# Edge product accumulated in one PSUM half, with the residual steps, the step semaphore and the row buffers reworked to match

A Trainium2 kernel in raw Bass, reviewed for correctness before it was run.

## The reference

~~~python
import numpy as np
import jax
import jax.numpy as jnp
def _softmax(x, axis=-1):
    return jax.nn.softmax(x, axis=axis)
def _gelu(x):
    return jax.nn.gelu(x, approximate=True)
def _silu(x):
    return jax.nn.silu(x)
def _sigmoid(x):
    return jax.nn.sigmoid(x)
def _layernorm(x, axis=-1, eps=1e-05):
    m = jnp.mean(x, axis=axis, keepdims=True)
    v = jnp.var(x, axis=axis, keepdims=True)
    return (x - m) / jnp.sqrt(v + eps)
def _scatter_add(tgt, idx, src, axis=0):
    return tgt.at[idx].add(src)
def _segment_sum(src, seg, n):
    return jax.ops.segment_sum(src, seg, n)
kernel_name = 'mk_adj_resnorm_d1_adj_r2_c579a3'
def setup_inputs(seed: int=0):
    np.random.seed(seed)
    _w = jnp.asarray
    def _rec_inputs():
        import jax
        import jax.numpy as jnp
        _gk = jax.random.key(seed)
        x = -0.0002928 + 1 * jax.random.normal(jax.random.fold_in(_gk, 1), (4096, 256), jnp.float32)
        _a = jax.random.bernoulli(jax.random.fold_in(_gk, 2), 0.00195312, (4096, 4096))
        _a = jnp.logical_or(_a, jnp.swapaxes(_a, -1, -2))
        _a = jnp.logical_or(_a, jnp.eye(4096, dtype=bool))
        _af = _a.astype(jnp.float32)
        _af = _af * jax.random.uniform(jax.random.fold_in(_gk, 3), (4096, 4096), jnp.float32, 0.05, 5.41998)
        adj = _af
        return (x, adj)
    x, adj = _rec_inputs()
    def _L0_gnn_setup():
        import jax, jax.numpy as jnp
        import numpy as np
        N = 4096
        D = 256
        EPS = 1e-12
        key = jax.random.key(seed)
        k1, k2 = jax.random.split(key)
        cur = jax.random.normal(k1, (N, D), dtype=jnp.float32)
        incidence_m = jax.random.normal(k2, (N, N), dtype=jnp.float32)
        return {'cur': cur, 'incidence_m': incidence_m}
    _L0_gnn_all = _L0_gnn_setup()
    _L0_gnn_in = {k: v for k, v in _L0_gnn_all.items() if k in ()}
    del _L0_gnn_all
    return {'x': x, 'adj': adj}
def reference(x, adj):
    import jax
    import jax.numpy as jnp
    def _L0_gnn_ref(cur, incidence_m):
        import jax, jax.numpy as jnp
        import numpy as np
        N = 4096
        D = 256
        EPS = 1e-12
        mask = incidence_m > 0
        head = jax.lax.stop_gradient(mask.astype(incidence_m.dtype))
        head = head / jnp.maximum(jnp.sqrt(jnp.sum(head * head, axis=-1, keepdims=True)), EPS)
        inc = incidence_m + head
        edge_fea = inc @ cur
        edge_degree = jnp.sum(inc, axis=-1, keepdims=True)
        return edge_fea / edge_degree
    x = _layernorm(x + _L0_gnn_ref(x, adj), axis=-1)
    return x
_drawn_inputs = setup_inputs
def setup_inputs(seed=0):
    import zlib
    import numpy as np
    out = dict(_drawn_inputs(seed))
    spreads = {}
    factors = {}
    for name, (base, spread) in spreads.items():
        noise = np.random.default_rng([zlib.crc32(name.encode()), seed]).standard_normal(out[name].shape)
        drawn = base * np.exp(spread * noise) if base else spread * noise
        out[name] = jnp.asarray(drawn.astype(out[name].dtype))
    for name, factor in factors.items():
        out[name] = (out[name] * factor).astype(out[name].dtype)
    return out
~~~

## The kernel before

This version passed the check below.

~~~python
import concourse.bass as bass
from concourse import mybir
from contextlib import ExitStack
def gnn_resnorm_kernel(nc: bass.Bass, x: bass.AP, adj: bass.AP, out: bass.AP):
    fp32 = mybir.dt.float32
    fp32r = mybir.dt.float32r
    bf16 = mybir.dt.bfloat16
    ALU = mybir.AluOpType
    ACT = mybir.ActivationFunctionType
    P = 128
    N, D = x.shape
    TILES = N // P
    SQ = 32
    G = P // SQ
    COLS = N // G
    B = COLS // SQ
    NATIVE = 6
    SPLIT = B - NATIVE
    EPS = 1e-5
    SIGN_SCALE = 2.0 ** 60
    SIGN_BIAS = -2.0 ** -90
    SLOT = 16 * G
    adj_v = adj.rearrange("(t q r) (g c) -> t g r q c", q=G, r=SQ, g=G)
    x_v = x.rearrange("(g b j) d -> g j b d", g=G, j=SQ)
    x_rows = x.rearrange("(t p) d -> t p d", p=P)
    out_rows = out.rearrange("(t p) d -> t p d", p=P)
    ctx = ExitStack()
    with ctx:
        def sb(name, shape, dt):
            return ctx.enter_context(nc.sbuf_tensor(name, shape, dt))
        def pb(name, shape, dt):
            return ctx.enter_context(nc.psum_tensor(name, shape, dt))
        def sem(name):
            return ctx.enter_context(nc.semaphore(name))
        raw = sb("raw", [P, 2, G, COLS], fp32)
        inc = sb("inc", [P, G, COLS], fp32)
        incT = sb("incT", [P, 2, B, G, SQ], fp32)
        inc_hi = sb("inc_hi", [P, 2, SPLIT, G, SQ], fp32r)
        inc_lo = sb("inc_lo", [P, 2, SPLIT, G, SQ], fp32r)
        x_split = sb("x_split", [P, SPLIT, 2, D], fp32r)
        x_native = sb("x_native", [P, NATIVE, D], fp32)
        rows = sb("rows", [P, max(7, SPLIT - B // 2), D], fp32)
        xres = rows[:, 0:2, :]
        sign_out = sb("sign_out", [P, COLS], bf16)
        part_sums = sb("part_sums", [P, 2, 2, G], fp32)
        count = sb("count", [P, 2, G], fp32)
        norm = sb("norm", [P, 2, G], fp32)
        half = sb("half", [P, G], fp32)
        minus_half = sb("minus_half", [P, 1], fp32)
        sign_bias = sb("sign_bias", [P, 1], fp32)
        table_load = sb("table_load", [P, 1], fp32)
        quad_sum = sb("quad_sum", [P, P], fp32)
        own_quarter = sb("own_quarter", [P, G], fp32)
        deg_pick = sb("deg_pick", [P, G], fp32)
        deg = sb("deg", [P, 1], fp32)
        rdeg = sb("rdeg", [P, 1], fp32)
        y_main = rows[:, 2, :]
        y = rows[:, 3:5, :]
        stats = sb("stats", [P, 6], fp32)
        stats_seen = sb("stats_seen", [P, 1], fp32)
        mean_var = sb("mean_var", [P, 2, 2], fp32)
        var_eps = sb("var_eps", [P, 2], fp32)
        rstd = sb("rstd", [P, 2], fp32)
        result = rows[:, 5:7, :]
        scaled = [pb(f"scaled{i}", [P, COLS], fp32) for i in range(2)]
        edge = [pb(f"edge{i}", [P, 512], fp32) for i in range(2)]
        sums = [pb(f"sums{i}", [P, 512], fp32) for i in range(2)]
        raw_in = [[sem(f"raw_in{s}{k}") for k in range(G)] for s in range(2)]
        x_in = [sem(f"x_in{i}") for i in range(2)]
        x_native_in = sem("x_native_in")
        x_hi_ready = sem("x_hi_ready")
        x_hi_pool_ready = sem("x_hi_pool_ready")
        x_lo_pool_ready = sem("x_lo_pool_ready")
        x_lo_ready = sem("x_lo_ready")
        xres_in = [sem(f"xres_in{s}") for s in range(2)]
        consts_ready = sem("consts_ready")
        const_step = sem("const_step")
        signs_ready = sem("signs_ready")
        summed = sem("summed")
        count_ready = sem("count_ready")
        norm_ready = sem("norm_ready")
        scaled_ready = sem("scaled_ready")
        inc_ready = sem("inc_ready")
        incT_ready = sem("incT_ready")
        hi_ready = sem("hi_ready")
        hi_pool_ready = sem("hi_pool_ready")
        lo_ready = sem("lo_ready")
        lo_dve_ready = sem("lo_dve_ready")
        native_done = sem("native_done")
        edge_ready = sem("edge_ready")
        dve_step = sem("dve_step")
        y_ready = sem("y_ready")
        var_ready = sem("var_ready")
        rstd_ready = sem("rstd_ready")
        result_ready = sem("result_ready")
        stored = [sem(f"stored{s}") for s in range(2)]
        block = ctx.enter_context(nc.Block())
        PAIRS = TILES // 2
        X_AT = [0, B // 4, B // 2, SPLIT]
        ACT_HI = [0, 3]
        POOL_HI = [1, 2]
        STEPS = 5
        def x_stage(c):
            if c < 2:
                half_buf = incT[:, 1, :, :, :].rearrange("p b q j -> p (b q j)")[:, X_AT[c] * D:X_AT[c + 1] * D]
            else:
                return rows[:, 0:SPLIT - B // 2, :]
            return half_buf.rearrange("p (b d) -> p b d", d=D)
        def x_part(c, h):
            return x_split[:, X_AT[c]:X_AT[c + 1], h, :]
        def hi_of(s, q):
            return inc_hi[:, s, :, q, :]
        @block.sync
        def _(sp):
            def load_quarter(t, s, k, reuse):
                if reuse:
                    sp.wait_ge(inc_ready, G * t - 2 * G + k + 1)
                sp.dma_start(raw[:, s, k, :],
                                 adj_v[t, :, :, k, :]).then_inc(raw_in[s][k], 16)
            def load_residual(t, s, reuse):
                if reuse:
                    sp.wait_ge(y_ready, t - 1)
                sp.dma_start(xres[:, s, :], x_rows[t]).then_inc(xres_in[s], 16)
            def store(t, s):
                sp.wait_ge(result_ready, t + 1)
                sp.dma_start(out_rows[t], result[:, s, :]).then_inc(stored[s], 16)
            for k in range(G):
                load_quarter(0, 0, k, False)
            for g in range(G):
                sp.dma_start(incT[SQ * g:SQ * (g + 1), 1, :, :, :].rearrange("p b q j -> p (b q j)"),
                             x_v[g, :, 0:X_AT[2], :]).then_inc(x_in[0], 16)
            for g in range(G):
                sp.dma_start(x_native[SQ * g:SQ * (g + 1), :, :], x_v[g, :, SPLIT:B, :]).then_inc(x_native_in, 16)
            for k in range(G):
                load_quarter(1, 1, k, False)
            for g in range(G):
                sp.dma_start(rows[SQ * g:SQ * (g + 1), 0:SPLIT - B // 2, :], x_v[g, :, X_AT[2]:SPLIT, :]).then_inc(x_in[1], 16)
            for s in range(2):
                for k in range(G):
                    load_quarter(2 + s, s, k, True)
                sp.wait_ge(x_lo_pool_ready, 2)
                load_residual(s, s, False)
            with sp.Fori(2, PAIRS) as u:
                for s in range(2):
                    t = 2 * u + s
                    for k in range(G):
                        load_quarter(t, s, k, True)
                    store(t - 4, s)
                    load_residual(t - 2, s, True)
            for s in range(2):
                store(TILES - 4 + s, s)
                load_residual(TILES - 2 + s, s, True)
            for s in range(2):
                store(TILES - 2 + s, s)
            for s in range(2):
                sp.wait_ge(stored[s], 16 * PAIRS)
        @block.scalar
        def _(act):
            def sign_quarter(t, s, u, q, first=False, reuse=True):
                act.wait_ge(raw_in[s][q], (u + 1) * 16)
                if not first:
                    act.wait_ge(signs_ready, G * t + q)
                if q == 0 and reuse:
                    act.wait_ge(summed, t - 1)
                nc.scalar.activation(sign_out[:, :], raw[:, s, q, :], ACT.Sign, scale=SIGN_SCALE,
                                     bias=sign_bias[:, 0:1], accum_out=part_sums[:, s, 1, q:q + 1]).then_inc(signs_ready, 1)
            def scale_quarter(t, s, q, reuse):
                if q == 0:
                    act.wait_ge(norm_ready, t + 1)
                if reuse or q >= 2:
                    act.wait_ge(inc_ready, G * t + q - 1)
                nc.scalar.mul(scaled[q % 2][:, :], raw[:, s, q, :], norm[:, s, q:q + 1]).then_inc(scaled_ready, 1)
            def round_quarter(t, s, q, reuse):
                if reuse:
                    act.wait_ge(edge_ready, t - 1)
                act.wait_ge(incT_ready, G * t + q + 1)
                nc.scalar.copy(hi_of(s, q), incT[:, s, 0:SPLIT, q, :]).then_inc(hi_ready, 1)
            act.wait_ge(consts_ready, 1)
            nc.scalar.activation(table_load[:, :], sign_bias[:, :], ACT.Sign)
            def tile(t, s, u, signs1=True, signs2=True):
                scale_quarter(t, s, 2, True)
                if signs1:
                    sign_quarter(t + 1, 1 - s, u + s, 2)
                    sign_quarter(t + 1, 1 - s, u + s, 3)
                round_quarter(t, s, 0, True)
                scale_quarter(t, s, 3, True)
                if signs2:
                    sign_quarter(t + 2, s, u + 1, 0)
                if signs1:
                    scale_quarter(t + 1, 1 - s, 0, True)
                if signs2:
                    sign_quarter(t + 2, s, u + 1, 1)
                if signs1:
                    scale_quarter(t + 1, 1 - s, 1, True)
                round_quarter(t, s, 3, True)
            for q in range(G):
                sign_quarter(0, 0, 0, q, first=(q == 0), reuse=False)
            def split_x_hi(c):
                act.wait_ge(x_in[c // 2], SLOT)
                nc.scalar.copy(x_part(c, 0), x_stage(c)).then_inc(x_hi_ready, 1)
            scale_quarter(0, 0, 0, False)
            scale_quarter(0, 0, 1, False)
            scale_quarter(0, 0, 2, False)
            scale_quarter(0, 0, 3, False)
            round_quarter(0, 0, 0, False)
            split_x_hi(1)
            for q in range(3):
                sign_quarter(1, 1, 0, q, reuse=False)
            round_quarter(0, 0, 3, False)
            sign_quarter(1, 1, 0, 3, reuse=False)
            split_x_hi(2)
            scale_quarter(1, 1, 0, True)
            scale_quarter(1, 1, 1, True)
            sign_quarter(2, 0, 1, 0)
            scale_quarter(1, 1, 2, True)
            scale_quarter(1, 1, 3, True)
            sign_quarter(2, 0, 1, 1)
            round_quarter(1, 1, 0, False)
            sign_quarter(2, 0, 1, 2)
            sign_quarter(2, 0, 1, 3)
            round_quarter(1, 1, 3, False)
            scale_quarter(2, 0, 0, True)
            scale_quarter(2, 0, 1, True)
            sign_quarter(3, 1, 1, 0)
            sign_quarter(3, 1, 1, 1)
            with act.Fori(1, PAIRS - 1) as u:
                tile(2 * u, 0, u)
                tile(2 * u + 1, 1, u)
            tile(TILES - 2, 0, PAIRS - 1, signs2=False)
            tile(TILES - 1, 1, PAIRS - 1, signs1=False, signs2=False)
        @block.gpsimd
        def _(pool):
            nc.gpsimd.memset(quad_sum[:, :], 0.0).then_inc(const_step, 1)
            nc.gpsimd.memset(half[:, :], 0.5)
            nc.gpsimd.memset(minus_half[:, :], -0.5)
            nc.gpsimd.memset(sign_bias[:, :], SIGN_BIAS)
            nc.gpsimd.memset(own_quarter[:, :], 0.0).then_inc(const_step, 1)
            pool.wait_ge(const_step, 2)
            for g in range(G):
                v = quad_sum[:, :].rearrange("p (g j) -> p g j", g=G)
                nc.gpsimd.affine_select(out=v, in_=v, compare_op=ALU.not_equal, fill=0.5, base=-SQ * g,
                                        pattern=[[0, G], [-1, SQ]], channel_multiplier=1).then_inc(const_step, 1)
                pool.wait_ge(const_step, 3 + g)
            for g in range(G):
                last = nc.gpsimd.memset(own_quarter[SQ * g:SQ * (g + 1), g:g + 1], 2.0)
            last.then_inc(consts_ready, 1)
            def norm_of(t, s):
                pool.wait_ge(count_ready, t + 1)
                nc.gpsimd.tensor_tensor(norm[:, s, :], count[:, s, :], half[:, :], ALU.pow).then_inc(norm_ready, 1)
            def rstd_of(t, s):
                pool.wait_ge(var_ready, t + 1)
                nc.gpsimd.tensor_tensor(rstd[:, s:s + 1], var_eps[:, s:s + 1], minus_half[:, :],
                                        ALU.pow).then_inc(rstd_ready, 1)
            def low_quarter(t, s, q, reuse=False, behind=None, also=0):
                if reuse:
                    pool.wait_ge(edge_ready, t - 1)
                if behind is not None:
                    pool.wait_ge(incT_ready, G * t + behind + 1)
                if q in ACT_HI:
                    pool.wait_ge(hi_ready, len(ACT_HI) * t + ACT_HI.index(q) + 1)
                else:
                    pool.wait_ge(hi_pool_ready, len(POOL_HI) * t + POOL_HI.index(q) + 1)
                nc.gpsimd.tensor_tensor(inc_lo[:, s, :, q, :], incT[:, s, 0:SPLIT, q, :], hi_of(s, q).bitcast(fp32),
                                        ALU.subtract).then_inc(lo_ready, 1 + also)
            def round_quarter(t, s, q):
                nc.gpsimd.tensor_scalar(hi_of(s, q), incT[:, s, 0:SPLIT, q, :], 1.0, 1.0,
                                        ALU.mult, ALU.mult).then_inc(hi_pool_ready, 1)
            norm_of(0, 0)
            pool.wait_ge(x_in[0], SLOT)
            nc.gpsimd.tensor_scalar(x_part(0, 0), x_stage(0), 1.0, 1.0, ALU.mult, ALU.mult).then_inc(x_hi_pool_ready, 1)
            pool.wait_ge(x_hi_pool_ready, 1)
            nc.gpsimd.tensor_tensor(x_part(0, 1), x_stage(0), x_part(0, 0).bitcast(fp32),
                                    ALU.subtract).then_inc(x_lo_pool_ready, 1)
            def tile(t, s, reuse=True, more=True):
                if more and reuse:
                    norm_of(t + 1, 1 - s)
                low_quarter(t, s, 0, reuse, behind=1)
                round_quarter(t, s, 1)
                if not reuse:
                    norm_of(t + 1, 1 - s)
                if reuse:
                    rstd_of(t - 2, s)
                low_quarter(t, s, 1, behind=2)
                round_quarter(t, s, 2)
                low_quarter(t, s, 2)
                low_quarter(t, s, 3)
            low_quarter(0, 0, 0, behind=2)
            round_quarter(0, 0, 1)
            round_quarter(0, 0, 2)
            low_quarter(0, 0, 1, also=2)
            norm_of(1, 1)
            pool.wait_ge(x_hi_ready, 2)
            nc.gpsimd.tensor_tensor(x_part(2, 1), x_stage(2), x_part(2, 0).bitcast(fp32),
                                    ALU.subtract).then_inc(x_lo_pool_ready, 1)
            tile(1, 1, reuse=False)
            with pool.Fori(1, PAIRS - 1) as u:
                tile(2 * u, 0)
                tile(2 * u + 1, 1)
            tile(TILES - 2, 0)
            tile(TILES - 1, 1, more=False)
            for s in range(2):
                rstd_of(TILES - 2 + s, s)
        @block.vector
        def _(dve):
            def split_x_lo(c):
                dve.wait_ge(x_hi_ready, 1)
                nc.vector.tensor_tensor(x_part(c, 1), x_stage(c), x_part(c, 0).bitcast(fp32),
                                        ALU.subtract).then_inc(x_lo_ready, 1)
            def low_quarter(t, s, q):
                if q in ACT_HI:
                    dve.wait_ge(hi_ready, ACT_HI.index(q) + 1)
                else:
                    dve.wait_ge(hi_pool_ready, POOL_HI.index(q) + 1)
                nc.vector.tensor_tensor(inc_lo[:, s, :, q, :], incT[:, s, 0:SPLIT, q, :], hi_of(s, q).bitcast(fp32),
                                        ALU.subtract).then_inc(lo_dve_ready, 1)
            def count_of(t, s):
                dve.wait_ge(summed, t + 1)
                nc.vector.tensor_scalar(count[:, s, :], sums[s][:, G:2 * G], float(N // 2), 1.0,
                                        ALU.add, ALU.max).then_inc(count_ready, 1)
            def inc_quarter(t, s, q, reuse, reuse_deg):
                if reuse:
                    dve.wait_ge(incT_ready, G * t - G + q + 1)
                if reuse_deg and q == 0:
                    dve.wait_ge(summed, t + 1)
                dve.wait_ge(scaled_ready, G * t + q + 1)
                nc.vector.scalar_tensor_tensor(inc[:, q, :], raw[:, s, q, :], 0.0, scaled[q % 2][:, :],
                                               ALU.is_gt, ALU.add,
                                               accum_out=part_sums[:, s, 0, q:q + 1]).then_inc(inc_ready, 1)
            def transpose_quarter(t, s, q, reuse):
                if reuse and q == 0:
                    dve.wait_ge(lo_ready, G * t - G)
                    dve.wait_ge(native_done, t - 1)
                dve.wait_ge(inc_ready, G * t + q + 1)
                nc.vector.transpose(incT[:, s, :, q, :],
                                    inc[:, q, :].rearrange("p (b j) -> p b j", j=SQ)).then_inc(incT_ready, 1)
            def residual(t, s, u):
                def step(ins, k):
                    ins.then_inc(dve_step, 1)
                def after(k):
                    dve.wait_ge(dve_step, STEPS * t + k)
                dve.wait_ge(summed, t + 3)
                step(nc.vector.scalar_tensor_tensor(deg_pick[:, :], sums[s][:, 0:G], 1.0, own_quarter[:, :],
                                                    ALU.mult, ALU.mult, accum_out=deg[:, :]), 1)
                yield
                after(1)
                step(nc.vector.reciprocal(rdeg[:, :], deg[:, :]), 2)
                yield
                dve.wait_ge(edge_ready, t + 1)
                dve.wait_ge(xres_in[s], 16 * (u + 1))
                after(2)
                step(nc.vector.scalar_tensor_tensor(y_main[:, :], edge[s][:, D:2 * D], rdeg[:, :], xres[:, s, :],
                                                    ALU.mult, ALU.add), 3)
                yield
                after(3)
                nc.vector.scalar_tensor_tensor(y[:, s, :], edge[s][:, 0:D], rdeg[:, :], y_main[:, :],
                                               ALU.mult, ALU.add).then_inc(y_ready, 1)
                yield
                dve.wait_ge(y_ready, t + 1)
                step(nc.vector.bn_stats(stats[:, :], y[:, s, :]), 4)
                yield
                after(4)
                nc.vector.tensor_copy(stats_seen[:, :], stats[:, 0:1])
                step(nc.vector.bn_aggr(mean_var[:, s, :], stats[:, :]), 5)
                yield
                after(5)
                nc.vector.tensor_scalar(var_eps[:, s:s + 1], mean_var[:, s, 1:2], EPS, None,
                                        ALU.add).then_inc(var_ready, 1)
                yield
            def normalise(t, s, u, reuse):
                dve.wait_ge(rstd_ready, t + 1)
                if reuse:
                    dve.wait_ge(stored[s], 16 * u)
                nc.vector.tensor_scalar(result[:, s, :], y[:, s, :], mean_var[:, s, 0:1], rstd[:, s:s + 1],
                                        ALU.subtract, ALU.mult).then_inc(result_ready, 1)
            def tile(t, s, u, reuse=True, before=True, reuse_slot=True, norm_before=True, reuse_result=True,
                     more=True, x_chunk=None):
                steps = residual(t - 2, s, u - 1) if before else iter(())
                inc_quarter(t, s, 0, reuse, before)
                next(steps, None)
                if norm_before:
                    normalise(t - 3, 1 - s, u - 2 + s, reuse_result)
                inc_quarter(t, s, 1, reuse, before)
                next(steps, None)
                if x_chunk == 2:
                    dve.wait_ge(x_lo_pool_ready, 1)
                    dve.wait_ge(x_lo_ready, 1)
                transpose_quarter(t, s, 0, reuse_slot)
                next(steps, None)
                inc_quarter(t, s, 2, reuse, before)
                next(steps, None)
                if more and x_chunk is None:
                    count_of(t + 1, 1 - s)
                transpose_quarter(t, s, 1, reuse_slot)
                next(steps, None)
                inc_quarter(t, s, 3, reuse, before)
                next(steps, None)
                transpose_quarter(t, s, 2, reuse_slot)
                next(steps, None)
                transpose_quarter(t, s, 3, reuse_slot)
                if x_chunk == 2:
                    count_of(t + 1, 1 - s)
                if x_chunk == 1:
                    low_quarter(t, s, 2)
                    low_quarter(t, s, 3)
                    count_of(t + 1, 1 - s)
                    split_x_lo(1)
            count_of(0, 0)
            tile(0, 0, 0, reuse=False, before=False, reuse_slot=False, norm_before=False, x_chunk=1)
            tile(1, 1, 0, before=False, reuse_slot=False, norm_before=False, x_chunk=2)
            tile(2, 0, 1, norm_before=False)
            tile(3, 1, 1, reuse_result=False)
            tile(4, 0, 2, reuse_result=False)
            tile(5, 1, 2)
            with dve.Fori(3, PAIRS - 1) as u:
                tile(2 * u, 0, u)
                tile(2 * u + 1, 1, u)
            tile(TILES - 2, 0, PAIRS - 1)
            tile(TILES - 1, 1, PAIRS - 1, more=False)
            normalise(TILES - 3, 1, PAIRS - 2, True)
            for s in range(2):
                for _ in residual(TILES - 2 + s, s, PAIRS - 1):
                    pass
                normalise(TILES - 2 + s, s, PAIRS - 1, True)
        @block.tensor
        def _(pe):
            def sum_signs(t, s):
                pe.wait_ge(signs_ready, G * t + G)
                nc.tensor.matmul(sums[s][:, G:2 * G], quad_sum[:, :], part_sums[:, s, 1, :],
                                 start=True, stop=True).then_inc(summed, 1)
            def sum_quadrants(t, s, reuse, signs):
                pe.wait_ge(incT_ready, G * t + G)
                if signs:
                    pe.wait_ge(signs_ready, G * t + 3 * G)
                pe.wait_ge(count_ready, t + 1)
                if reuse:
                    pe.wait_ge(dve_step, STEPS * t - 2 * STEPS + 1)
                nc.tensor.matmul(sums[s][:, 0:2 * G], quad_sum[:, :], part_sums[:, s, :, :].rearrange("p k q -> p (k q)"),
                                 start=True, stop=True).then_inc(summed, 1)
            def native_products(t, s, reuse, first, signs):
                pe.wait_ge(incT_ready, G * t + G)
                if reuse:
                    pe.wait_ge(y_ready, t - 1)
                if first:
                    pe.wait_ge(x_native_in, 16 * G)
                for n in range(NATIVE):
                    last = nc.tensor.matmul(edge[s][:, 0:D], incT[:, s, SPLIT + n, :, :].rearrange("p q j -> p (q j)"),
                                            x_native[:, n, :], start=(n == 0), stop=False)
                    if n == SUMS_AT:
                        if first:
                            sum_signs(1, 1)
                        else:
                            sum_quadrants(t, s, reuse, signs)
                last.then_inc(native_done, 1)
            def split_products(t, s, b0, b1, first):
                if b0 == 0:
                    pe.wait_ge(lo_ready, G * t + G)
                    if first:
                        pe.wait_ge(lo_dve_ready, 2)
                for b in range(b0, b1):
                    if first and b in X_AT:
                        if b == X_AT[1]:
                            pe.wait_ge(x_lo_ready, 1)
                        else:
                            pe.wait_ge(x_lo_pool_ready, 1 + X_AT.index(b) // 2)
                    for c0, c1 in ((0, D), (D, 2 * D)) if b == 0 else ((0, 2 * D),):
                        nc.tensor.matmul(edge[s][:, c0:c1], inc_hi[:, s, b, :, :].rearrange("p q j -> p (q j)"),
                                         x_split[:, b, :, :].rearrange("p h d -> p (h d)")[:, c0:c1],
                                         start=False, stop=False)
                    last = nc.tensor.matmul(edge[s][:, D:2 * D], inc_lo[:, s, b, :, :].rearrange("p q j -> p (q j)"),
                                            x_split[:, b, 0, :], start=False, stop=(b == SPLIT - 1))
                if b1 == SPLIT:
                    last.then_inc(edge_ready, 1)
            pe.wait_ge(consts_ready, 1)
            sum_signs(0, 0)
            SUMS_AT = 3
            FIRST_SUMS_AT = 18
            def tile(t, s, reuse=True, signs=True, first=False):
                native_products(t, s, reuse, first, signs)
                split_products(t, s, 0, FIRST_SUMS_AT if first else SPLIT, first)
                if first:
                    sum_quadrants(t, s, False, True)
                    split_products(t, s, FIRST_SUMS_AT, SPLIT, first)
            tile(0, 0, reuse=False, first=True)
            tile(1, 1, reuse=False)
            with pe.Fori(1, PAIRS - 1) as u:
                for s in range(2):
                    tile(2 * u + s, s)
            tile(TILES - 2, 0, signs=False)
            tile(TILES - 1, 1, signs=False)
_INS = ["x", "adj"]
def kernel(**inputs):
    import numpy as _np
    import concourse.bacc as _bacc
    from concourse import mybir as _mybir
    from concourse.bass_utils import run_bass_kernel_spmd as _run
    nc = _bacc.Bacc("TRN2", target_bir_lowering=False, num_devices=1)
    arrays, args = {}, []
    for name in _INS:
        a = _np.ascontiguousarray(inputs[name])
        arrays[f"in_{name}_dram"] = a
        args.append(nc.dram_tensor(f"in_{name}_dram", a.shape, _mybir.dt.from_np(a.dtype), kind="ExternalInput").ap())
    shape = inputs["x"].shape
    args.append(nc.dram_tensor("out_0_dram", shape, _mybir.dt.float32, kind="ExternalOutput").ap())
    gnn_resnorm_kernel(nc, *args)
    r = _run(nc, [arrays], core_ids=[0])
    return r.results[0]["out_0_dram"]
~~~

## The change

The three partial products of the split matrix multiply (high by high, high by low, low by high) now all accumulate with the native products in columns `0:D` of `edge[s]`, so PSUM does the final addition. The vector engine then needs a single `scalar_tensor_tensor` to form `y`, and the intermediate row `y_main` goes away. `STEPS` falls from 5 to 4 and the row views are packed closer. An empty `yield` keeps the remaining residual steps at their old places among the transposes.

~~~diff
--- before.py
+++ after.py
@@ -38,9 +38,9 @@
         inc_hi = sb("inc_hi", [P, 2, SPLIT, G, SQ], fp32r)
         inc_lo = sb("inc_lo", [P, 2, SPLIT, G, SQ], fp32r)
         x_split = sb("x_split", [P, SPLIT, 2, D], fp32r)
         x_native = sb("x_native", [P, NATIVE, D], fp32)
-        rows = sb("rows", [P, max(7, SPLIT - B // 2), D], fp32)
+        rows = sb("rows", [P, max(6, SPLIT - B // 2), D], fp32)
         xres = rows[:, 0:2, :]
         sign_out = sb("sign_out", [P, COLS], bf16)
         part_sums = sb("part_sums", [P, 2, 2, G], fp32)
         count = sb("count", [P, 2, G], fp32)
@@ -53,16 +53,15 @@
         own_quarter = sb("own_quarter", [P, G], fp32)
         deg_pick = sb("deg_pick", [P, G], fp32)
         deg = sb("deg", [P, 1], fp32)
         rdeg = sb("rdeg", [P, 1], fp32)
-        y_main = rows[:, 2, :]
-        y = rows[:, 3:5, :]
+        y = rows[:, 2:4, :]
         stats = sb("stats", [P, 6], fp32)
         stats_seen = sb("stats_seen", [P, 1], fp32)
         mean_var = sb("mean_var", [P, 2, 2], fp32)
         var_eps = sb("var_eps", [P, 2], fp32)
         rstd = sb("rstd", [P, 2], fp32)
-        result = rows[:, 5:7, :]
+        result = rows[:, 4:6, :]
         scaled = [pb(f"scaled{i}", [P, COLS], fp32) for i in range(2)]
         edge = [pb(f"edge{i}", [P, 512], fp32) for i in range(2)]
         sums = [pb(f"sums{i}", [P, 512], fp32) for i in range(2)]
         raw_in = [[sem(f"raw_in{s}{k}") for k in range(G)] for s in range(2)]
@@ -98,9 +97,9 @@
         PAIRS = TILES // 2
         X_AT = [0, B // 4, B // 2, SPLIT]
         ACT_HI = [0, 3]
         POOL_HI = [1, 2]
-        STEPS = 5
+        STEPS = 4
         def x_stage(c):
             if c < 2:
                 half_buf = incT[:, 1, :, :, :].rearrange("p b q j -> p (b q j)")[:, X_AT[c] * D:X_AT[c + 1] * D]
             else:
@@ -333,37 +332,34 @@
                 dve.wait_ge(inc_ready, G * t + q + 1)
                 nc.vector.transpose(incT[:, s, :, q, :],
                                     inc[:, q, :].rearrange("p (b j) -> p b j", j=SQ)).then_inc(incT_ready, 1)
             def residual(t, s, u):
-                def step(ins, k):
+                def step(ins):
                     ins.then_inc(dve_step, 1)
                 def after(k):
                     dve.wait_ge(dve_step, STEPS * t + k)
                 dve.wait_ge(summed, t + 3)
                 step(nc.vector.scalar_tensor_tensor(deg_pick[:, :], sums[s][:, 0:G], 1.0, own_quarter[:, :],
-                                                    ALU.mult, ALU.mult, accum_out=deg[:, :]), 1)
+                                                    ALU.mult, ALU.mult, accum_out=deg[:, :]))
                 yield
                 after(1)
-                step(nc.vector.reciprocal(rdeg[:, :], deg[:, :]), 2)
+                step(nc.vector.reciprocal(rdeg[:, :], deg[:, :]))
+                yield
                 yield
                 dve.wait_ge(edge_ready, t + 1)
                 dve.wait_ge(xres_in[s], 16 * (u + 1))
                 after(2)
-                step(nc.vector.scalar_tensor_tensor(y_main[:, :], edge[s][:, D:2 * D], rdeg[:, :], xres[:, s, :],
-                                                    ALU.mult, ALU.add), 3)
+                nc.vector.scalar_tensor_tensor(y[:, s, :], edge[s][:, 0:D], rdeg[:, :], xres[:, s, :],
+                                               ALU.mult, ALU.add).then_inc(y_ready, 1)
+                yield
+                dve.wait_ge(y_ready, t + 1)
+                step(nc.vector.bn_stats(stats[:, :], y[:, s, :]))
                 yield
                 after(3)
-                nc.vector.scalar_tensor_tensor(y[:, s, :], edge[s][:, 0:D], rdeg[:, :], y_main[:, :],
-                                               ALU.mult, ALU.add).then_inc(y_ready, 1)
-                yield
-                dve.wait_ge(y_ready, t + 1)
-                step(nc.vector.bn_stats(stats[:, :], y[:, s, :]), 4)
+                nc.vector.tensor_copy(stats_seen[:, :], stats[:, 0:1])
+                step(nc.vector.bn_aggr(mean_var[:, s, :], stats[:, :]))
                 yield
                 after(4)
-                nc.vector.tensor_copy(stats_seen[:, :], stats[:, 0:1])
-                step(nc.vector.bn_aggr(mean_var[:, s, :], stats[:, :]), 5)
-                yield
-                after(5)
                 nc.vector.tensor_scalar(var_eps[:, s:s + 1], mean_var[:, s, 1:2], EPS, None,
                                         ALU.add).then_inc(var_ready, 1)
                 yield
             def normalise(t, s, u, reuse):
@@ -461,14 +457,14 @@
                         if b == X_AT[1]:
                             pe.wait_ge(x_lo_ready, 1)
                         else:
                             pe.wait_ge(x_lo_pool_ready, 1 + X_AT.index(b) // 2)
-                    for c0, c1 in ((0, D), (D, 2 * D)) if b == 0 else ((0, 2 * D),):
-                        nc.tensor.matmul(edge[s][:, c0:c1], inc_hi[:, s, b, :, :].rearrange("p q j -> p (q j)"),
-                                         x_split[:, b, :, :].rearrange("p h d -> p (h d)")[:, c0:c1],
-                                         start=False, stop=False)
-                    last = nc.tensor.matmul(edge[s][:, D:2 * D], inc_lo[:, s, b, :, :].rearrange("p q j -> p (q j)"),
-                                            x_split[:, b, 0, :], start=False, stop=(b == SPLIT - 1))
+                    hi = inc_hi[:, s, b, :, :].rearrange("p q j -> p (q j)")
+                    lo = inc_lo[:, s, b, :, :].rearrange("p q j -> p (q j)")
+                    nc.tensor.matmul(edge[s][:, 0:D], hi, x_split[:, b, 0, :], start=False, stop=False)
+                    nc.tensor.matmul(edge[s][:, 0:D], hi, x_split[:, b, 1, :], start=False, stop=False)
+                    last = nc.tensor.matmul(edge[s][:, 0:D], lo, x_split[:, b, 0, :], start=False,
+                                            stop=(b == SPLIT - 1))
                 if b1 == SPLIT:
                     last.then_inc(edge_ready, 1)
             pe.wait_ge(consts_ready, 1)
             sum_signs(0, 0)
~~~

## The check

The check is the build for the chip, then a run in the instruction-level simulator with its race detector on. The run must end, and the outputs must be finite and agree with the reference within bounds. The ways it can end:

A. it passes
B. a data race: two accesses to the same memory (SBUF, PSUM or DRAM) that nothing orders, a PSUM bank conflict among them
C. a semaphore race: a wait that different increments can meet, or an increment or clear that is not ordered with a wait and can change what the wait sees
D. deadlock or hang: instructions wait on each other for ever, whether the build finds the cycle, the simulator stops, or the run times out
E. NaN or inf turns up in an output or on the way
F. wrong values: finite, but they differ from the reference by more than the check allows
G. a read of memory that was never written or still holds another tile's data, or an access out of bounds
H. the build refuses the kernel: no space, an operand or instruction that the hardware rules do not allow, or a check of the builder such as low-precision accumulation
I. the chip stops the program with an error

## The review, before the run

Constants: N=4096, D=256, TILES=32, G=4, B=32, NATIVE=6, SPLIT=26, `X_AT=[0,8,16,26]`.

**Step semaphore (highest risk).** Per tile, `dve_step` is incremented by `deg_pick`, `reciprocal`, `bn_stats` and `bn_aggr`. That is four, matching `STEPS = 4`.
- `after(1)` guards `deg`, `after(2)` guards `rdeg`, `after(3)` guards `stats`, and `after(4)` guards `mean_var`. Each names the right producer.
- Each increment is waited on before the next is issued, so no other increment can meet a wait.
- PE waits `STEPS * t - 2 * STEPS + 1` = 4(t-2)+1. That is `deg_pick` of tile t-2, the last reader of `sums[s][:, 0:G]`. The formula uses the name, so no stale 5 remains.

**Generator positions.** `tile` calls `next(steps, None)` seven times. The new segments are deg_pick, reciprocal, empty, y, bn_stats, bn_aggr and var_eps, which is seven. `var_eps` is therefore still emitted before the tile ends, and `var_ready` still counts one per tile. The final `for _ in residual(...)` drains any number of yields.

**Deadlock.** The wait on `edge_ready` moves from the third slot to the fourth, and `y_ready` is still signalled in the fourth. A wait moved later on DVE, with no signal moved later, cannot close a new cycle. PE has no new waits.

**edge[s].**
- PE writes `0:D`; the first native matmul has `start=(n == 0)`. The Trainium skill's page on PSUM says this clears the written-bits of the whole bank on those quadrants and overwrites its output.
- The other 5 native and all 78 split matmuls use `start=False` on the same columns and accumulate. The interleaved sums matmul writes `sums[s]`, another bank, so its `start=True` clears nothing here.
- `last` is the low product of b=25, carrying `edge_ready`. Earlier matmuls complete before it in PE order.
- Columns `D:2D` are never written now. The only reader takes `edge[s][:, 0:D]`, so no unwritten word is read.
- Reuse: `native_products(t)` waits `y_ready` ≥ t-1, which is `y` of t-2, now the only reader. Bank conflict is closed by the same wait.

**Row buffers.** `max(6, SPLIT - B // 2)` is 10, as before, so the third x stage `rows[:, 0:10, :]` still fits. The views `0:2`, `2:4` and `4:6` are disjoint, and `y_main` has no remaining user.
- First overwrite of the stage: `y` waits `xres_in`, whose load follows `sp.wait_ge(x_lo_pool_ready, 2)`. Pool's subtract behind that count waits `x_hi_ready` ≥ 2, so both stage readers have finished. The first `result` write comes later on the same chain.
- `xres[s]` reload waits `y_ready` ≥ t-1; `y` is now its direct reader, so this is exact.
- `rdeg` is read by `y(t)`; the next reciprocal comes after DVE has waited `y_ready` ≥ t+1.
- - `y[s]` is read by `bn_stats` and `normalise`, both earlier in DVE order than the `reciprocal` that `after(2)` waits for before the rewrite two tiles later, as before.
- `result[s]` keeps its `stored[s]` waits.

**First tile gates.** The waits at b=0, 8 and 16 still come before the three matmuls of their b. The split at `FIRST_SUMS_AT` = 18 is unchanged.

**Operands.** The stationary views `[P,128]` and the fp32r moving views `[P,256]` match forms already used: the old low product and the b=0 high product. The `y` instruction has one PSUM tensor, one SBUF tensor and a `[P,1]` scalar, exactly as `y_main` had. The `step(ins)` callers all drop the second argument.

**Numerics.** The terms are hi·x_hi, hi·x_lo and lo·x_hi for 26 blocks, plus 6 native blocks. None is lost or doubled. Small terms now round into the larger fp32 sum at each step instead of once; that is ordinary fp32 accumulation error. `rdeg` now multiplies the total once, which is the same algebra.

**Least trusted place:** the `dve_step` renumbering together with the extra `yield`, because one miscount there would move every later wait. Both counts come out right.

A 95%, B 1%, C 0.5%, D 1%, E 0.5%, F 1%, G 0.5%, H 0.4%, I 0.1%

Forecast: A.

## The result

The version passed the check.

## Which parts matter

Each of these was run through the same check:

- the change without its part at lines 42 to 42 (from `rows = sb("rows", [P, max(7, SPLIT - B // 2), D], fp32)`) of the kernel before: passed the check

## Why

The version passed. What follows is why the code allows that.

**Step semaphore.** `residual` now makes four increments of `dve_step` per tile: `deg_pick`, `reciprocal`, `bn_stats` and `bn_aggr`. `STEPS = 4` matches. The waits `after(1)` to `after(4)` stand before the readers of `deg`, `rdeg`, `stats` and `mean_var`. PE's `pe.wait_ge(dve_step, STEPS * t - 2 * STEPS + 1)` uses the same name and becomes 4(t-2)+1, the `deg_pick` of tile t-2, which is the reader of `sums[s][:, 0:G]`.

Had `STEPS` stayed at 5 (not run), tile 0 would still go through. In tile 1 the `deg_pick` would bring the count to 5, and `after(1)` would wait for 6. The only instructions that raise the count stand behind that wait in the vector engine's own queue, so it would hang.

**Accumulation in one half.** `native_products` opens columns `0:D` with `start=(n == 0)`. The other 5 native and 3 × 26 = 78 split matmuls use `start=False` on the same columns. The sums matmul between them writes `sums[s]`, a different bank, so its `start=True` does not disturb the group.

The old version already added fp32r products onto the native fp32 sum in `0:D`. The change sends two more kinds of product there. It also drops the use of columns `D:2D`, which no matmul opened with a start of its own.

The reader moved with the writers: `y` takes only `edge[s][:, 0:D]`. Keeping an old reader of `edge[s][:, D:2 * D]` (not run) would have read words that no matmul writes any more.

**Order around `edge[s]`.** The increment of `edge_ready` sits on the low product of the last block, behind every other matmul of the group on PE. `y` waits `edge_ready` at t + 1. The next writer of the bank waits `pe.wait_ge(y_ready, t - 1)`, which covers `y` of tile t-2, now the only vector read of it.

**Residual input.** The old `y_main` read `xres`, and `y` followed it through `after(3)`. Now `y` reads `xres` itself and increments `y_ready`. The reload's `sp.wait_ge(y_ready, t - 1)` therefore still covers the last reader.

**Slots among the transposes.** With the empty `yield` there are seven segments for seven `next` calls in `tile`. `y`, `bn_stats`, `bn_aggr` and `var_eps` keep slots four to seven. The waits on `edge_ready` and `xres_in` and the one in `after(2)` move from slot three to slot four, past `inc_quarter(t, s, 2, ...)`. No increment that another engine waits for moves later, so no new cycle arises.

Leaving the `yield` out (not run) would run those four steps one slot earlier. The old version already waited for `edge_ready` in slot three, so by reading it serves placement rather than correctness.

**Row buffers.** The views `0:2`, `2:4` and `4:6` do not overlap. The stage of the third x chunk covers rows 0 to 9. Before `y` first writes there it waits `xres_in`, and that load was issued after `sp.wait_ge(x_lo_pool_ready, 2)`, which stands behind both readers of the stage.

The size line changes nothing: `max(7, 10)` and `max(6, 10)` are both 10. The run with that line left out passed, as it had to, and gives no evidence about the repacking.

**What the evidence does not settle.** No run separates the accumulation change from the step renumbering or from the `yield`. The output error is not shown, so how close the new order of additions comes to the bound is unknown. Whether the version is faster is not shown either.

## On a chip

The pass does not show how the chip rounds fp32r products added one by one to a larger fp32 sum, nor the time gained or lost; nothing shown settles either. By the code, every accumulated column is opened by the first native matmul of its tile, and the Trainium skill's PSUM page says such a matmul overwrites its output, so written-bits left by an earlier kernel should not matter.

## The review in hindsight

The forecast was right. The deciding steps were the count of four increments against `STEPS = 4`, and the check that "The only reader takes `edge[s][:, 0:D]`, so no unwritten word is read." Together they close two places where a half-finished edit could have shown.

The review also worked out that `max(6, SPLIT - B // 2)` is still 10. That predicts the passing run with the line left out.

One reason is loosely put. The review names the extra `yield` as part of the least trusted place because "one miscount there would move every later wait". The waits inside `residual` carry their own numbers, and the generator keeps its order, so a missing empty `yield` would move the steps one slot earlier without changing any count. The old version already waited for `edge_ready` in the third slot. One `yield` too many (not run) would be worse: `var_eps` would fall outside the seven `next` calls, so `tile` would not issue that `var_ready` increment. Counting the segments was therefore worth doing, beside `STEPS` against the increments.

## What to carry to other kernels

When a step is removed from a chain that shares one counting semaphore, recount the increments per tile and compare them with every wait that uses the stride, on other engines too. When partial sums move to other PSUM columns, check that every matmul and the reader moved together, that one start opens the columns, and that the wait for reuse names the instruction that is now the last reader. Work out size expressions such as a `max` before giving an edit to them any weight.
